# A change to a kernel

A Trainium2 kernel in Tile for eight cores. Each change is traced through the code before it is run; then its result is given, and at the end why.

## The inputs

From the reference program:

~~~python
kernel_name = 'mk_xattn_ffn_d1_seqx_r4_665f51'
~~~

The reference program's inputs, by name, type and shape, before any split over the cores:

~~~text
x: bfloat16 [16, 256, 256]
ctx_1024: bfloat16 [16, 256, 256]
L0_xattn_Wq: bfloat16 [256, 256]
L0_xattn_bq: bfloat16 [256]
L0_xattn_Wk: bfloat16 [256, 256]
L0_xattn_bk: bfloat16 [256]
L0_xattn_Wv: bfloat16 [256, 256]
L0_xattn_bv: bfloat16 [256]
L0_ffn_Wg: bfloat16 [256, 8]
L0_ffn_W1: bfloat16 [8, 256, 1024]
L0_ffn_b1: bfloat16 [8, 1024]
L0_ffn_W2: bfloat16 [8, 1024, 256]
L0_ffn_b2: bfloat16 [8, 256]
~~~

## The kernel

This version passes the check below.

~~~python
import concourse.bass as bass
import concourse.tile as tile
from concourse import mybir
from concourse.masks import make_identity
BF = mybir.dt.bfloat16
F32 = mybir.dt.float32
I32 = mybir.dt.int32
ALU = mybir.AluOpType
ACT = mybir.ActivationFunctionType
AX = mybir.AxisListType
NT = 4
D = 256
NE = 8
FF = 1024
NJ = 8
KSEL = 1024
IC = 3
ITERS = 8
NC_ = 8
CAP = 96
EARLY = 4
BLOCKS = ((0, 2), (1, 3))
GROUPS = [list(range(8))]
def input_shard_spec():
    c = ("core_a", "core_b", "hbm")
    return {"x": (c, None, None), "ctx_1024": (c, None, None)}
def kernel(tc, ins, outs):
    nc = tc.nc
    x, ctx = ins["x"], ins["ctx_1024"]
    out = outs[0]
    with (
        tc.sbuf_pool(name="const", bufs=1) as cp,
        tc.sbuf_pool(name="work", bufs=2) as wp,
        tc.psum_pool(name="ps", bufs=1) as pp,
    ):
        xs = cp.tile([128, NT, D], BF, name="xs")
        cs = cp.tile([128, NT, D], BF, name="cs")
        wq = cp.tile([128, 2, D], BF, name="wq")
        wk = cp.tile([128, 2, D], BF, name="wk")
        wv = cp.tile([128, 2, D], BF, name="wv")
        bq = cp.tile([128, 2], BF, name="bq")
        bk = cp.tile([128, 2], BF, name="bk")
        bvb = cp.tile([128, D], BF, name="bvb")
        wg = cp.tile([128, 2, NE], BF, name="wg")
        b1 = cp.tile([128, NE, NJ], BF, name="b1")
        b2 = cp.tile([NE, D], BF, name="b2")
        w1 = [cp.tile([128, 2, FF], BF, name=f"w1_{e}") for e in range(NE)]
        w2 = [cp.tile([128, NJ, D], BF, name=f"w2_{e}") for e in range(NE)]
        nc.scalar.preload_act_table_set("natural_log_exp_and_others")
        warm = cp.tile([128, 512], BF, name="warm")
        nc.vector.memset(warm[:], 0.0)
        eps = cp.tile([128, 1], F32, name="eps")
        nc.vector.memset(eps[:], 1e-5)
        nc.sync.dma_start(out=xs[:].rearrange("p (b s) d -> p b s d", s=2), in_=x.rearrange("b (p s) d -> p b s d", s=2))
        nc.scalar.dma_start(out=cs[:].rearrange("p (b s) d -> p b s d", s=2), in_=ctx.rearrange("b (p s) d -> p b s d", s=2))
        nc.sync.dma_start(out=wk[:], in_=ins["L0_xattn_Wk"].rearrange("(k p) e -> p k e", p=128))
        nc.scalar.dma_start(out=wq[:], in_=ins["L0_xattn_Wq"].rearrange("(k p) e -> p k e", p=128))
        nc.sync.dma_start(out=bk[:], in_=ins["L0_xattn_bk"].rearrange("(p m) -> p m", m=2))
        nc.scalar.dma_start(out=bq[:], in_=ins["L0_xattn_bq"].rearrange("(p m) -> p m", m=2))
        nc.sync.dma_start(out=wv[:], in_=ins["L0_xattn_Wv"].rearrange("(k p) e -> p k e", p=128))
        nc.sync.dma_start(out=wg[:], in_=ins["L0_ffn_Wg"].rearrange("(k p) e -> p k e", p=128))
        nc.sync.dma_start(out=bvb[:], in_=ins["L0_xattn_bv"][:].unsqueeze(0).broadcast_to((128, D)))
        nc.sync.dma_start(out=b1[:], in_=ins["L0_ffn_b1"].rearrange("e (p j) -> p e j", j=NJ))
        nc.sync.dma_start(out=b2[:], in_=ins["L0_ffn_b2"][:, :])
        def load_expert(e, parts, after=None):
            w1v = ins["L0_ffn_W1"][e].rearrange("(k p) f -> p k f", p=128)
            w2v = ins["L0_ffn_W2"][e].rearrange("(p j) d -> p j d", j=NJ)
            ds = []
            if parts == 1:
                ds.append(nc.sync.dma_start(out=w1[e][:], in_=w1v))
                ds.append(nc.sync.dma_start(out=w2[e][:], in_=w2v))
            else:
                for k in range(2):
                    ds.append(nc.sync.dma_start(out=w1[e][:, k], in_=w1v[:, k]))
                for k in range(2):
                    ds.append(nc.sync.dma_start(out=w2[e][:, 4 * k:4 * k + 4], in_=w2v[:, 4 * k:4 * k + 4]))
            if after is not None:
                for d in ds:
                    tc.add_manual_dep(d.ins, after.ins.name,
                                      mybir.DependencyInfo(mybir.DependencyClass.Sync, mybir.DependencyReason.DATA))
        for e in range(EARLY):
            load_expert(e, 1)
        ident = cp.tile([128, 128], BF, name="ident")
        make_identity(nc, ident[:])
        ones_b = cp.tile([128, 128], BF, name="ones_b")
        nc.gpsimd.memset(ones_b[:], 1.0)
        upper = cp.tile([128, 128], BF, name="upper")
        nc.gpsimd.affine_select(out=upper[:], in_=ones_b[:], pattern=[[1, 128]], compare_op=ALU.is_gt,
                                fill=0.0, base=0, channel_multiplier=-1)
        iota1 = cp.tile([128, CAP], BF, name="iota1")
        nc.gpsimd.iota(iota1[:], pattern=[[1, CAP]], base=1, channel_multiplier=0, allow_small_or_imprecise_dtypes=True)
        pc = cp.tile([128, NE], I32, name="pc")
        nc.gpsimd.iota(pc[:], pattern=[[-1, NE]], base=0, channel_multiplier=1)
        rem = cp.tile([128, NE], I32, name="rem")
        nc.vector.tensor_scalar(rem[:], pc[:], 7, None, op0=ALU.bitwise_and)
        mask8 = cp.tile([128, NE], BF, name="mask8")
        nc.vector.tensor_scalar(mask8[:], rem[:], 0, None, op0=ALU.is_equal)
        cvec = cp.tile([128, 1], F32, name="cvec")
        nc.vector.tensor_scalar(cvec[:], rem[:, 0:1], 1, None, op0=ALU.add)
        steps = cp.tile([128, ITERS], F32, name="steps")
        for i in range(ITERS):
            nc.gpsimd.memset(steps[:, i:i + 1], 2.0 * float(NC_ + 1) ** -(i + 1))
        def pst(dt=F32, tag="mm", bufs=None):
            n = 512 if dt == F32 else 1024
            return pp.tile([128, n], dt, name=tag, tag=tag, bufs=bufs or {"mm": 3, "hid": 3, "tr": 1, "sm": 1}[tag])
        with tc.manual_schedule(engines={mybir.EngineType.PE, mybir.EngineType.Activation, mybir.EngineType.DVE}):
            wps = pst(tag="mm")
            for i in range(7):
                nc.tensor.matmul(wps[:], lhsT=warm[:, 0:128], rhs=warm[:], start=True, stop=True)
            def stats(src, b):
                mv = wp.tile([128, 2, 2], F32, name="mv", bufs=4)
                for s in range(2):
                    st = wp.tile([128, 6], F32, name="st", bufs=4)
                    nc.vector.bn_stats(st[:], src[:, 2 * b + s, :])
                    nc.vector.bn_aggr(mv[:, s, :], st[:])
                r = wp.tile([128, 2], F32, name="rstd", bufs=4)
                nc.scalar.activation(r[:], mv[:, :, 1], ACT.Ln, bias=eps[:])
                nc.scalar.activation(r[:], r[:], ACT.Exp, scale=-0.5)
                return mv, r
            def apply(src, dst, b, mv, r):
                for s in range(2):
                    nc.vector.tensor_scalar(dst[:, 2 * b + s, :], src[:, 2 * b + s, :], mv[:, s, 0:1], r[:, s:s + 1],
                                            op0=ALU.subtract, op1=ALU.mult)
            def transpose_pair(src, dstT, b, copy, tag):
                ps = pst(BF, tag)
                v = ps[:].rearrange("p (k c) -> p k c", k=2)
                for k in range(2):
                    for s in range(2):
                        nc.tensor.transpose(v[:, k, s * 128:s * 128 + 128], src[:, 2 * b + s, k * 128:(k + 1) * 128], ident[:])
                copy(dstT[:, :, b * 256:(b + 1) * 256], v[:, :, 0:256])
            xn = cp.tile([128, NT, D], BF, name="xn")
            xnT = cp.tile([128, 2, 512], BF, name="xnT")
            ctxT = cp.tile([128, 2, 512], BF, name="ctxT")
            KT = cp.tile([128, 2, 512], BF, name="KT")
            QT = cp.tile([128, 2, 512], BF, name="QT")
            V = cp.tile([128, NT, D], BF, name="V")
            xb = cp.tile([128, NT, D], BF, name="xb")
            x1 = cp.tile([128, NT, D], F32, name="x1")
            y = cp.tile([128, NT, D], BF, name="y")
            yT = cp.tile([128, 2, 512], BF, name="yT")
            def stat(src, b):
                mv = wp.tile([128, 2, 2], F32, name="mv", bufs=4)
                for s in range(2):
                    st = wp.tile([128, 6], F32, name="st", bufs=4)
                    nc.vector.bn_stats(st[:], src[:, 2 * b + s, :])
                    nc.vector.bn_aggr(mv[:, s, :], st[:])
                return mv
            def rstd_ln(mv):
                r = wp.tile([128, 2], F32, name="rstd", bufs=4)
                nc.scalar.activation(r[:], mv[:, :, 1], ACT.Ln, bias=eps[:])
                return r
            def rstd_exp(r):
                nc.scalar.activation(r[:], r[:], ACT.Exp, scale=-0.5)
            def tpair(src, b, tag):
                ps = pst(BF, tag)
                v = ps[:].rearrange("p (k c) -> p k c", k=2)
                for k in range(2):
                    for s in range(2):
                        nc.tensor.transpose(v[:, k, s * 128:s * 128 + 128], src[:, 2 * b + s, k * 128:(k + 1) * 128], ident[:])
                return v[:, :, 0:256]
            bkf = cp.tile([128, 2], F32, name="bkf")
            bqf = cp.tile([128, 2], F32, name="bqf")
            bqs = cp.tile([128, 2], F32, name="bqs")
            nc.gpsimd.tensor_copy(bkf[:], bk[:])
            nc.gpsimd.tensor_copy(bqf[:], bq[:])
            nc.gpsimd.tensor_scalar(bqs[:], bqf[:], 0.0625, None, op0=ALU.mult)
            sq = cp.tile([128, 2, NE], BF, name="sq")
            nc.gpsimd.tensor_tensor(sq[:], wg[:], wg[:], op=ALU.mult)
            wgr = cp.tile([128, 2, NE, NE], BF, name="wgr")
            nc.gpsimd.tensor_copy(wgr[:], wg[:].unsqueeze(3).broadcast_to((128, 2, NE, NE)))
            for t in range(NT):
                nc.gpsimd.tensor_tensor(xb[:, t, :], xs[:, t, :], bvb[:], op=ALU.add)
            def stat2(src, b, engs="vv"):
                mv = wp.tile([128, 2, 2], F32, name="mv", bufs=4)
                sts = []
                for s in range(2):
                    st = wp.tile([128, 6], F32, name="st", bufs=4)
                    nc.vector.bn_stats(st[:], src[:, 2 * b + s, :])
                    sts.append(st)
                for s in range(2):
                    nc.vector.bn_aggr(mv[:, s, :], sts[s][:])
                return mv
            def fill(n):
                ps = pst(tag="sm")
                for i in range(n):
                    nc.tensor.matmul(ps[:], lhsT=warm[:, 0:128], rhs=warm[:], start=True, stop=True)
            mv0 = stat2(xs, 0)
            r0 = rstd_ln(mv0)
            rstd_exp(r0)
            cps = [tpair(cs, 0, "tr"), tpair(cs, 1, "sm")]
            nc.scalar.copy(ctxT[:, :, 0:256], cps[0])
            mv1 = stat2(xs, 1)
            apply(xs, xn, 0, mv0, r0)
            r1 = rstd_ln(mv1)
            rstd_exp(r1)
            nc.scalar.copy(ctxT[:, :, 256:512], cps[1])
            xps = [tpair(xn, 0, "hid")]
            apply(xs, xn, 1, mv1, r1)
            nc.vector.tensor_copy(xnT[:, :, 0:256], xps[0])
            xps.append(tpair(xn, 1, "hid"))
            nc.vector.tensor_copy(xnT[:, :, 256:512], xps[1])
            for m in range(2):
                ps = pst(tag="mm")
                for k in range(2):
                    nc.tensor.matmul(ps[:], lhsT=wk[:, k, m::2], rhs=ctxT[:, k, :], start=(k == 0), stop=(k == 1))
                nc.scalar.activation(KT[:, m, :], ps[:], ACT.Identity, bias=bkf[:, m:m + 1])
            for m in range(2):
                ps = pst(tag=("hid", "mm")[m])
                for k in range(2):
                    nc.tensor.matmul(ps[:], lhsT=wq[:, k, m::2], rhs=xnT[:, k, :], start=(k == 0), stop=(k == 1))
                if m == 0:
                    nc.scalar.activation(QT[:, m, :], ps[:], ACT.Identity, bias=bqs[:, m:m + 1], scale=0.0625)
                else:
                    nc.vector.tensor_scalar(QT[:, m, :], ps[:], bqf[:, m:m + 1], 0.0625, op0=ALU.add, op1=ALU.mult)
            vps = []
            for b in range(2):
                ps = pst(tag="mm")
                vps.append(ps)
                for s in range(2):
                    t = 2 * b + s
                    for k in range(2):
                        nc.tensor.matmul(ps[:, s * D:(s + 1) * D], lhsT=ctxT[:, k, t * 128:(t + 1) * 128], rhs=wv[:, k, :],
                                         start=(k == 0), stop=(k == 1))
            rps = pst(tag="tr")
            for k in range(2):
                nc.tensor.matmul(rps[:, 0:NE], lhsT=ones_b[:], rhs=sq[:, k, :], start=(k == 0), stop=(k == 1))
            nc.scalar.copy(V[:, 0:2, :].rearrange("p a d -> p (a d)"), vps[0][:])
            rng = cp.tile([128, 1], F32, name="rng")
            nc.vector.reduce_max(rng[:], rps[:, 0:NE], axis=AX.X)
            nc.vector.tensor_scalar(rng[:], rng[:], 16.5 * 16.5, 1e-12, op0=ALU.mult, op1=ALU.add)
            P = [wp.tile([128, 2, 256], BF, name="P", bufs=2) for b in range(2)]
            sm = [wp.tile([128, 2], F32, name="sm", bufs=2) for b in range(2)]
            scv = []
            for b in range(2):
                sc = pst(tag="hid")
                v = sc[:].rearrange("p (s c) -> p s c", s=2)
                scv.append(v)
                for s in range(2):
                    t = 2 * b + s
                    for k in range(2):
                        nc.tensor.matmul(v[:, s, :], lhsT=QT[:, k, t * 128:(t + 1) * 128], rhs=KT[:, k, b * 256:(b + 1) * 256],
                                         start=(k == 0), stop=(k == 1))
            fill(4)
            for b in range(2):
                for s in range(2):
                    nm = wp.tile([128, 1], F32, name="nm", bufs=4)
                    nc.vector.reduce_max(nm[:], scv[b][:, s, :], axis=AX.X, negate=True)
                    nc.scalar.activation(P[b][:, s, :], scv[b][:, s, :], ACT.Exp, bias=nm[:], accum_out=sm[b][:, s:s + 1])
            nc.vector.tensor_copy(V[:, 2:4, :].rearrange("p a d -> p (a d)"), vps[1][:])
            rix = []
            for b in range(2):
                r = wp.tile([128, 2], F32, name="ri", bufs=2)
                rix.append(r)
            PT = []
            for b in range(2):
                pT = pst(BF, ("tr", "sm")[b])
                pv = pT[:].rearrange("p (k c) -> p k c", k=2)
                for s in range(2):
                    for k in range(2):
                        nc.tensor.transpose(pv[:, k, s * 128:s * 128 + 128], P[b][:, s, k * 128:(k + 1) * 128], ident[:])
                PTx = wp.tile([128, 2, 256], BF, name="PT", bufs=2)
                (nc.vector.tensor_copy if b == 0 else nc.scalar.copy)(PTx[:], pv[:, :, 0:256])
                nc.vector.reciprocal(rix[b][:], sm[b][:])
                PT.append(PTx)
            nc.scalar.activation(rng[:], rng[:], ACT.Ln)
            nc.scalar.activation(rng[:], rng[:], ACT.Exp, scale=0.5)
            avp = []
            for b in range(2):
                a_ = pst(tag="mm")
                avp.append(a_)
                for s in range(2):
                    for k in range(2):
                        nc.tensor.matmul(a_[:, s * D:(s + 1) * D], lhsT=PT[b][:, k, s * 128:(s + 1) * 128], rhs=V[:, b * 2 + k, :],
                                         start=(k == 0), stop=(k == 1))
            fill(9)
            mvy = [wp.tile([128, 2, 2], F32, name="mvy", bufs=2) for b in range(2)]
            ry = []
            for b in range(2):
                st = wp.tile([128, 6], F32, name="st", bufs=4)
                sums = wp.tile([128, 1], F32, name="sums", bufs=2)
                nmean = wp.tile([128, 1], F32, name="nmean", bufs=2)
                sqj = wp.tile([128, D], BF, name="sqj", bufs=2)
                for s in (1, 0):
                    t = 2 * b + s
                    nc.vector.scalar_tensor_tensor(x1[:, t, :], avp[b][:, s * D:(s + 1) * D], rix[b][:, s:s + 1], xb[:, t, :],
                                                   op0=ALU.mult, op1=ALU.add, **({"accum_out": sums[:]} if s else {}))
                    if s == 1:
                        nc.vector.tensor_scalar(nmean[:], sums[:], -1.0 / D, None, op0=ALU.mult)
                        nc.vector.tensor_scalar(mvy[b][:, 1, 0:1], sums[:], 1.0 / D, None, op0=ALU.mult)
                        nc.scalar.activation(sqj[:], x1[:, t, :], ACT.Square, bias=nmean[:], scale=1.0, accum_out=sums[:])
                nc.vector.bn_stats(st[:], x1[:, 2 * b, :])
                nc.vector.bn_aggr(mvy[b][:, 0, :], st[:])
                r = wp.tile([128, 2], F32, name="rstd", bufs=4)
                nc.scalar.activation(r[:, 1:2], sums[:], ACT.Ln, bias=eps[:], scale=1.0 / D)
                nc.scalar.activation(r[:, 0:1], mvy[b][:, 0, 1:2], ACT.Ln, bias=eps[:])
                rstd_exp(r)
                ry.append(r)
            tc.keep_in_program_order(nc.scalar.preload_act_table_set("gelu_and_others"))
            csteps = cp.tile([128, ITERS], F32, name="csteps")
            los = cp.tile([128, ITERS + 1], F32, name="los")
            cand0 = cp.tile([128, 1], F32, name="cand0")
            lps = [pst(tag="hid") for b in range(2)]
            lt_ps = pst(tag="hid")
            lt = lt_ps[:, 0:NT * NE].rearrange("p (t e) -> p t e", e=NE)
            lmine = cp.tile([NE * NE, 512], F32, name="lmine")
            ltok = cp.tile([128, NT, NE], F32, name="ltok")
            for b, s, eng in ((0, 1, nc.gpsimd), (0, 0, nc.vector), (1, 1, nc.gpsimd), (1, 0, nc.vector)):
                eng.tensor_scalar(y[:, 2 * b + s, :], x1[:, 2 * b + s, :], mvy[b][:, s, 0:1], ry[b][:, s:s + 1],
                                  op0=ALU.subtract, op1=ALU.mult)
            nc.gpsimd.tensor_scalar(steps[:], steps[:], rng[:], None, op0=ALU.mult)
            nc.gpsimd.tensor_scalar(csteps[:], steps[:], cvec[:], None, op0=ALU.mult)
            nc.gpsimd.tensor_scalar(los[:, 0:1], rng[:], -1.0, None, op0=ALU.mult)
            nc.gpsimd.tensor_tensor(cand0[:], csteps[:, 0:1], los[:, 0:1], op=ALU.add)
            for b in range(2):
                tv = tpair(y, b, ("tr", "sm")[b])
                nc.vector.tensor_copy(yT[:, :, b * 256:(b + 1) * 256], tv)
                for k in range(2):
                    nc.tensor.matmul(lps[b][0:NE * NE, 0:256], lhsT=wgr[:, k].rearrange("p e c -> p (e c)"),
                                     rhs=yT[:, k, b * 256:(b + 1) * 256], start=(k == 0), stop=(k == 1))
                nc.scalar.copy(lmine[:, b * 256:(b + 1) * 256], lps[b][0:NE * NE, 0:256])
            for t in range(NT):
                for k in range(2):
                    nc.tensor.matmul(lt[:, t, :], lhsT=yT[:, k, t * 128:(t + 1) * 128], rhs=wg[:, k, :], start=(k == 0), stop=(k == 1))
            nc.vector.tensor_copy(ltok[:], lt)
            lexp = cp.tile([128, 256], F32, name="lexp")
            ysh = cp.tile([128, NT, D], BF, name="ysh")
            lsh = cp.tile([128, NT, NE], F32, name="lsh")
            with tc.collective(replica_groups=GROUPS, shared_outs=[lexp[:], ysh[:], lsh[:]], sems=3) as cc:
                s0, s1, s2 = cc.sems
                i0 = cc.remote_dma_broadcast_einops(lexp[:], lmine[:], remote_sem=s0, rearrange="R (S c) (j f) -> S (R j c) f",
                                                    sizes={"j": 2, "c": 8})
                i2 = cc.remote_dma_broadcast_einops(lsh[:], ltok[:], remote_sem=s2, rearrange="R (S j) t e -> S (R j) t e")
                i1 = cc.remote_dma_broadcast_einops(ysh[:], y[:], remote_sem=s1, rearrange="R (S j) t d -> S (R j) t d")
                cc.wait_inc(s0, i0, acquire=[lexp[:]])
                cc.wait_inc(s2, i2, acquire=[lsh[:]])
                cc.wait_inc(s1, i1, acquire=[ysh[:]])
            cand = [cand0]
            def search(i):
                junk = wp.tile([128, 256], BF, name="junk")
                cnt = wp.tile([128, 1], F32, name="cnt")
                cnt8 = wp.tile([128, NE], BF, name="cnt8")
                ge = wp.tile([128, NE], F32, name="ge")
                kk = wp.tile([128, 1], F32, name="kk")
                first = nc.vector.tensor_scalar(junk[:], lexp[:], cand[0][:], None, op0=ALU.is_ge, op1=ALU.add, accum_out=cnt[:])
                nc.vector.tensor_scalar(cnt8[:], mask8[:], cnt[:], None, op0=ALU.mult)
                tot = pst(tag="sm")
                nc.tensor.matmul(tot[:, 0:NE], lhsT=ones_b[:], rhs=cnt8[:], start=True, stop=True)
                if i + 1 < ITERS:
                    base = wp.tile([128, 1], F32, name="base")
                    nc.vector.tensor_tensor(base[:], los[:, i:i + 1], csteps[:, i + 1:i + 2], op=ALU.add)
                nc.vector.tensor_scalar(ge[:], tot[:, 0:NE], KSEL - 0.5, None, op0=ALU.is_ge, op1=ALU.add, accum_out=kk[:])
                if i + 1 < ITERS:
                    c = wp.tile([128, 1], F32, name="cand")
                    nc.vector.scalar_tensor_tensor(c[:], kk[:], steps[:, i:i + 1], base[:], op0=ALU.mult, op1=ALU.add)
                    cand[0] = c
                nc.vector.scalar_tensor_tensor(los[:, i + 1:i + 2], kk[:], steps[:, i:i + 1], los[:, i:i + 1], op0=ALU.mult, op1=ALU.add)
                return first
            def share(i, name):
                thr = cp.tile([128, NE, 1], F32, name=name)
                with tc.collective(replica_groups=GROUPS, shared_outs=[thr[:]], sems=1) as cc:
                    (s,) = cc.sems
                    n = cc.remote_dma_broadcast_einops(thr[:], los[:, i:i + 1], remote_sem=s, repeat="R p f -> S p R f")
                    cc.wait_inc(s, n, acquire=[thr[:]])
                return thr
            def gates(l, thr, name, dt):
                m = cp.tile([128, NT, NE], dt, name=name)
                i = nc.vector.tensor_tensor(m[:], l[:], thr[:].rearrange("p e o -> p (e o)").unsqueeze(1).broadcast_to((128, NT, NE)), op=ALU.is_ge)
                return m, i
            hid0 = cp.tile([128, NJ, 512], BF, name="hid0")
            o0 = cp.tile([128, NT, D], BF, name="o0")
            def dense():
                for j in range(NJ):
                    ps = pst(tag="hid")
                    for k in range(2):
                        nc.tensor.matmul(ps[:], lhsT=w1[0][:, k, j::NJ], rhs=yT[:, k, :], start=(k == 0), stop=(k == 1))
                        if k == 1:
                            nc.scalar.activation(hid0[:, j, :], ps[:], ACT.Gelu, bias=b1[:, 0, j:j + 1])
                        yield 2
                for h in range(2):
                    o = pst()
                    for s in range(2):
                        t = 2 * h + s
                        for j in range(NJ):
                            nc.tensor.matmul(o[:, s * D:(s + 1) * D], lhsT=hid0[:, j, t * 128:(t + 1) * 128], rhs=w2[0][:, j, :],
                                             start=(j == 0), stop=(j == NJ - 1))
                            if s == 1 and j == NJ - 1:
                                nc.scalar.copy(o0[:, 2 * h:2 * h + 2, :].rearrange("p s d -> p (s d)"), o[:])
                            yield 1
            dgen = dense()
            def adv(n):
                while n > 0:
                    c = next(dgen, None)
                    if c is None:
                        return
                    n -= c
            G = cp.tile([128, NT, NE], F32, name="G")
            G0 = cp.tile([128, NT], F32, name="G0")
            adv(18)
            gate = search(0)
            load_expert(4, 2, gate)
            adv(11)
            search(1)
            adv(11)
            search(2)
            thr_c = share(IC, "thr_c")
            adv(11)
            search(3)
            mc, gate = gates(lsh, thr_c, "mc", BF)
            load_expert(5, 2, gate)
            load_expert(6, 2, gate)
            adv(11)
            pos = pst(tag="tr")
            pv = pos[:, 0:NT * NE].rearrange("p (t e) -> p t e", e=NE)
            nc.tensor.matmul(pos[:, 0:NT * NE], lhsT=upper[:], rhs=mc[:].rearrange("p t e -> p (t e)"), start=True, stop=False)
            nc.tensor.matmul(pos[:, 2 * NE:4 * NE], lhsT=ones_b[:], rhs=mc[:, 0:2, :].rearrange("p t e -> p (t e)"), start=False, stop=True)
            psel = cp.tile([128, NT, NE], F32, name="psel")
            nc.vector.scalar_tensor_tensor(psel[:], pv, 1.0, mc[:], op0=ALU.add, op1=ALU.mult)
            nc.scalar.activation(G[:], lsh[:], ACT.Tanh, scale=0.5)
            nc.vector.tensor_scalar(G[:], G[:], 0.5, 0.5, op0=ALU.mult, op1=ALU.add)
            nc.scalar.activation(G0[:], ltok[:, :, 0], ACT.Tanh, scale=0.5)
            nc.gpsimd.tensor_scalar(G0[:], G0[:], 0.5, 0.5, op0=ALU.mult, op1=ALU.add)
            thr_f = [None]
            Gm = cp.tile([128, NT, NE], F32, name="Gm")
            gT = cp.tile([NE, NT, 128], BF, name="gT")
            x1s = cp.tile([128, NT, D], BF, name="x1s")
            def final_gates():
                thr = thr_f[0]
                m, gate = gates(lsh, thr, "mf", F32)
                load_expert(7, 2, gate)
                nc.vector.tensor_tensor(Gm[:], m[:], G[:], op=ALU.mult)
                Gmb = cp.tile([128, NT, NE], BF, name="Gmb")
                nc.vector.tensor_copy(Gmb[:], Gm[:])
                gps = pst(BF, "tr")
                for t in range(NT):
                    nc.tensor.transpose(gps[0:NE, t * 128:(t + 1) * 128], Gmb[:, t, :], ident[:])
                nc.vector.tensor_copy(gT[:], gps[0:NE, 0:512].rearrange("p (t c) -> p t c", t=NT))
            def send_x1():
                thr = thr_f[0]
                g0 = cp.tile([128, NT], F32, name="g0")
                nc.vector.scalar_tensor_tensor(g0[:], ltok[:, :, 0], thr[:, 0, :], G0[:], op0=ALU.is_ge, op1=ALU.mult)
                x1b = cp.tile([128, NT, D], BF, name="x1b")
                for t in range(NT):
                    nc.vector.scalar_tensor_tensor(x1b[:, t, :], o0[:, t, :], g0[:, t:t + 1], x1[:, t, :], op0=ALU.mult, op1=ALU.add)
                with tc.collective(replica_groups=GROUPS, shared_outs=[x1s[:]], sems=1) as cc:
                    (s,) = cc.sems
                    n = cc.remote_dma_broadcast_einops(x1s[:], x1b[:], remote_sem=s, rearrange="R (S j) t d -> S (R j) t d")
                    cc.wait_inc(s, n, acquire=[x1s[:]])
            acc = [None, None]
            res = cp.tile([128, 2, 2, D], BF, name="res")
            every = [cp.tile([128, 8, 2, D], BF, name=f"every{i}") for i in range(2)]
            def gather(bi, e):
                sel = wp.tile([128, 2, CAP], BF, name="sel", bufs=5)
                for i, t in enumerate(BLOCKS[bi]):
                    nc.vector.tensor_scalar(sel[:, i, :], iota1[:], psel[:, t, e:e + 1], None, op0=ALU.is_equal)
                g = pst()
                for k in range(2):
                    for i, t in enumerate(BLOCKS[bi]):
                        nc.tensor.matmul(g[:, k * CAP:(k + 1) * CAP], lhsT=ysh[:, t, k * 128:(k + 1) * 128], rhs=sel[:, i, :],
                                         start=(i == 0), stop=(i == 1))
                ys = wp.tile([128, 2, CAP], BF, name="ys", bufs=3)
                nc.vector.tensor_copy(ys[:].rearrange("p k c -> p (k c)"), g[:, 0:2 * CAP])
                return sel, ys
            def ffn1(e, ys, hid, qs):
                for q in qs:
                    ps = pst(tag="hid")
                    for i in range(2):
                        j = 2 * q + i
                        for k in range(2):
                            nc.tensor.matmul(ps[:, i * CAP:(i + 1) * CAP], lhsT=w1[e][:, k, j::NJ], rhs=ys[:, k, :],
                                             start=(k == 0), stop=(k == 1))
                    for i in range(2):
                        j = 2 * q + i
                        nc.scalar.activation(hid[:, j, :], ps[:, i * CAP:(i + 1) * CAP], ACT.Gelu, bias=b1[:, e, j:j + 1])
            def ffn2(e, hid):
                o = pst()
                for j in range(NJ):
                    nc.tensor.matmul(o[0:CAP, 0:D], lhsT=hid[:, j, :], rhs=w2[e][:, j, :], start=(j == 0), stop=(j == NJ - 1))
                os_ = wp.tile([CAP, D], BF, name="os", bufs=5)
                nc.vector.tensor_copy(os_[:], o[0:CAP, 0:D])
                return os_
            def scale_sel(bi, e, sel):
                sg = wp.tile([128, 2, CAP], BF, name="sg", bufs=4)
                for i, t in enumerate(BLOCKS[bi]):
                    nc.gpsimd.tensor_scalar(sg[:, i, :], sel[:, i, :], Gm[:, t, e:e + 1], None, op0=ALU.mult)
                return sg
            def seltr(sg):
                ps = pst(BF, "tr")
                for i in range(2):
                    nc.tensor.transpose(ps[0:CAP, i * 128:(i + 1) * 128], sg[:, i, :], ident[:])
                sT = wp.tile([CAP, 256], BF, name="sT", bufs=4)
                nc.vector.tensor_copy(sT[:], ps[0:CAP, 0:256])
                return sT
            def combine(bi, e, sT, os_, last):
                if acc[bi] is None:
                    acc[bi] = pst(tag="sm")
                    for i, t in enumerate(BLOCKS[bi]):
                        nc.tensor.matmul(acc[bi][:, i * D:(i + 1) * D], lhsT=gT[:, t, :], rhs=b2[:], start=(i == 0), stop=False,
                                         skip_group_check=True)
                for i in range(2):
                    nc.tensor.matmul(acc[bi][:, i * D:(i + 1) * D], lhsT=sT[:, i * 128:(i + 1) * 128], rhs=os_[:], start=False, stop=last,
                                     skip_group_check=True)
            def finish(bi):
                for i, t in enumerate(BLOCKS[bi]):
                    nc.vector.tensor_tensor(res[:, bi, i, :], acc[bi][:, i * D:(i + 1) * D], x1s[:, t, :], op=ALU.add)
                with tc.collective(replica_groups=GROUPS, shared_outs=[every[bi][:]], sems=1) as cc:
                    (s,) = cc.sems
                    n = cc.remote_dma_broadcast_einops(every[bi][:].rearrange("p r i d -> p r (i d)"), res[:, bi].rearrange("p i d -> p (i d)"),
                                                       remote_sem=s, repeat="R p f -> S p R f")
                    cc.wait_inc(s, n, acquire=[every[bi][:]])
                ov = out.rearrange("(r b) (sc j s) d -> r j sc b s d", b=2, sc=8, j=16)
                for sc in range(8):
                    for b in range(2):
                        eng = nc.sync
                        eng.dma_start(out=ov[:, :, sc, b, bi, :], in_=every[bi][:, sc, b, :])
            units = [(bi, e) for bi in range(2) for e in range(1, NE)]
            n = len(units)
            sel, ys, hid, os_, sg, sT = ({} for _ in range(6))
            def gather_u(u):
                if u < n:
                    sel[u], ys[u] = gather(*units[u])
            def ffn1_u(u, qs):
                if u < n:
                    if u not in hid:
                        hid[u] = wp.tile([128, NJ, CAP], BF, name="hids", bufs=3)
                    ffn1(units[u][1], ys[u], hid[u], qs)
            def ffn2_u(u):
                if 0 <= u < n:
                    os_[u] = ffn2(units[u][1], hid[u])
            def sg_u(u):
                if u < n:
                    sg[u] = scale_sel(*units[u], sel[u])
            def combine_u(u):
                bi, e = units[u]
                combine(bi, e, sT[u], os_[u], last=(e == NE - 1))
                if e == NE - 1:
                    finish(bi)
            def seltr_u(u):
                if u < n:
                    sT[u] = seltr(sg[u])
            search(4)
            gather_u(0)
            adv(100)
            ffn1_u(0, (0, 1))
            search(5)
            gather_u(1)
            ffn1_u(0, (2, 3))
            ffn1_u(1, (0, 1))
            search(6)
            gather_u(2)
            ffn1_u(1, (2, 3))
            ffn2_u(0)
            search(7)
            thr_f[0] = share(ITERS, "thr_f")
            ffn1_u(2, (0, 1))
            gather_u(3)
            ffn1_u(2, (2, 3))
            ffn2_u(1)
            final_gates()
            sg_u(0)
            sg_u(1)
            send_x1()
            sg_u(2)
            nxt = 0
            for u in range(3, n + 2):
                ffn1_u(u, (0, 1))
                gather_u(u + 1)
                sg_u(u)
                if nxt <= u - 2 and nxt not in sT:
                    seltr_u(nxt)
                ffn1_u(u, (2, 3))
                if u > 3:
                    pass
                ffn2_u(u - 1)
                for _ in range(2):
                    if nxt <= u - 2:
                        if nxt not in sT:
                            seltr_u(nxt)
                        combine_u(nxt)
                        nxt += 1
                seltr_u(nxt)
~~~

## The check

Each version is built for the chip and then run in the instruction-level simulator with its race detector on. The run must end, and the outputs must be finite and agree with the reference within bounds. A version can fail by a data race, a semaphore race, a deadlock, NaN or inf, wrong values, a read of memory that it has not written, or a refusal by the build. The simulator fills memory that was never written with NaN and refuses most reads of bytes that still belong to an earlier tile. Tile gives a tile its slot at its first write; tiles of one tag take their slots in the order in which the code first writes them, while other ready work may be reordered; a deadlock over slots is found when the kernel is built. The race detector takes semaphore waits and drains, with what follows from them, as order. Queue order serves between TensorE's matmuls and transposes, except in the row-tile case below; on another engine it does not order a compute instruction's write after an earlier compute instruction's read, whatever the distance. It also counts as data races, when nothing orders them, two engines on one PSUM bank and 32-partition quadrant, reads included; two matmuls from different row tiles of one tiling mode into one bank and quadrant; and two Pool instructions in which different Q7 cores both read or both write the same 16 partitions, the cores being counted from each operand's start partition. A wait on an engine's compute instruction covers its earlier compute instructions. Most reads of SBUF or PSUM bytes last written under another tensor's name are refused, padding included.

## Change 1, to the kernel above

~~~diff
--- before.py
+++ after.py
@@ -91,12 +91,6 @@
         nc.gpsimd.iota(iota1[:], pattern=[[1, CAP]], base=1, channel_multiplier=0, allow_small_or_imprecise_dtypes=True)
         pc = cp.tile([128, NE], I32, name="pc")
         nc.gpsimd.iota(pc[:], pattern=[[-1, NE]], base=0, channel_multiplier=1)
-        rem = cp.tile([128, NE], I32, name="rem")
-        nc.vector.tensor_scalar(rem[:], pc[:], 7, None, op0=ALU.bitwise_and)
-        mask8 = cp.tile([128, NE], BF, name="mask8")
-        nc.vector.tensor_scalar(mask8[:], rem[:], 0, None, op0=ALU.is_equal)
-        cvec = cp.tile([128, 1], F32, name="cvec")
-        nc.vector.tensor_scalar(cvec[:], rem[:, 0:1], 1, None, op0=ALU.add)
         steps = cp.tile([128, ITERS], F32, name="steps")
         for i in range(ITERS):
             nc.gpsimd.memset(steps[:, i:i + 1], 2.0 * float(NC_ + 1) ** -(i + 1))
@@ -203,7 +197,10 @@
                 ps = pst(tag="mm")
                 for k in range(2):
                     nc.tensor.matmul(ps[:], lhsT=wk[:, k, m::2], rhs=ctxT[:, k, :], start=(k == 0), stop=(k == 1))
-                nc.scalar.activation(KT[:, m, :], ps[:], ACT.Identity, bias=bkf[:, m:m + 1])
+                if m == 0:
+                    nc.scalar.activation(KT[:, m, :], ps[:], ACT.Identity, bias=bkf[:, m:m + 1])
+                else:
+                    nc.vector.tensor_scalar(KT[:, m, :], ps[:], bkf[:, m:m + 1], None, op0=ALU.add)
             for m in range(2):
                 ps = pst(tag=("hid", "mm")[m])
                 for k in range(2):
@@ -212,6 +209,18 @@
                     nc.scalar.activation(QT[:, m, :], ps[:], ACT.Identity, bias=bqs[:, m:m + 1], scale=0.0625)
                 else:
                     nc.vector.tensor_scalar(QT[:, m, :], ps[:], bqf[:, m:m + 1], 0.0625, op0=ALU.add, op1=ALU.mult)
+            P = [wp.tile([128, 2, 256], BF, name="P", bufs=2) for b in range(2)]
+            sm = [wp.tile([128, 2], F32, name="sm", bufs=2) for b in range(2)]
+            scv = []
+            for b in range(2):
+                sc = pst(tag="hid")
+                v = sc[:].rearrange("p (s c) -> p s c", s=2)
+                scv.append(v)
+                for s in range(2):
+                    t = 2 * b + s
+                    for k in range(2):
+                        nc.tensor.matmul(v[:, s, :], lhsT=QT[:, k, t * 128:(t + 1) * 128], rhs=KT[:, k, b * 256:(b + 1) * 256],
+                                         start=(k == 0), stop=(k == 1))
             vps = []
             for b in range(2):
                 ps = pst(tag="mm")
@@ -221,36 +230,26 @@
                     for k in range(2):
                         nc.tensor.matmul(ps[:, s * D:(s + 1) * D], lhsT=ctxT[:, k, t * 128:(t + 1) * 128], rhs=wv[:, k, :],
                                          start=(k == 0), stop=(k == 1))
-            rps = pst(tag="tr")
+            rps = pst(tag="hid")
             for k in range(2):
                 nc.tensor.matmul(rps[:, 0:NE], lhsT=ones_b[:], rhs=sq[:, k, :], start=(k == 0), stop=(k == 1))
-            nc.scalar.copy(V[:, 0:2, :].rearrange("p a d -> p (a d)"), vps[0][:])
             rng = cp.tile([128, 1], F32, name="rng")
-            nc.vector.reduce_max(rng[:], rps[:, 0:NE], axis=AX.X)
-            nc.vector.tensor_scalar(rng[:], rng[:], 16.5 * 16.5, 1e-12, op0=ALU.mult, op1=ALU.add)
-            P = [wp.tile([128, 2, 256], BF, name="P", bufs=2) for b in range(2)]
-            sm = [wp.tile([128, 2], F32, name="sm", bufs=2) for b in range(2)]
-            scv = []
-            for b in range(2):
-                sc = pst(tag="hid")
-                v = sc[:].rearrange("p (s c) -> p s c", s=2)
-                scv.append(v)
-                for s in range(2):
-                    t = 2 * b + s
-                    for k in range(2):
-                        nc.tensor.matmul(v[:, s, :], lhsT=QT[:, k, t * 128:(t + 1) * 128], rhs=KT[:, k, b * 256:(b + 1) * 256],
-                                         start=(k == 0), stop=(k == 1))
-            fill(4)
-            for b in range(2):
-                for s in range(2):
-                    nm = wp.tile([128, 1], F32, name="nm", bufs=4)
-                    nc.vector.reduce_max(nm[:], scv[b][:, s, :], axis=AX.X, negate=True)
-                    nc.scalar.activation(P[b][:, s, :], scv[b][:, s, :], ACT.Exp, bias=nm[:], accum_out=sm[b][:, s:s + 1])
-            nc.vector.tensor_copy(V[:, 2:4, :].rearrange("p a d -> p (a d)"), vps[1][:])
+            nms = []
+            for b in range(2):
+                nm = wp.tile([128, 2], F32, name="nm", bufs=2)
+                nms.append(nm)
+                nc.vector.reduce_max(nm[:], scv[b], axis=AX.X, negate=True)
+                for s in range(2):
+                    nc.scalar.activation(P[b][:, s, :], scv[b][:, s, :], ACT.Exp, bias=nm[:, s:s + 1], accum_out=sm[b][:, s:s + 1])
+            nc.vector.tensor_copy(V[:, 0:2, :].rearrange("p a d -> p (a d)"), vps[0][:])
             rix = []
             for b in range(2):
                 r = wp.tile([128, 2], F32, name="ri", bufs=2)
                 rix.append(r)
+            rem = cp.tile([128, NE], I32, name="rem")
+            mask8 = cp.tile([128, NE], BF, name="mask8")
+            cvec = cp.tile([128, 1], F32, name="cvec")
+            fill(2)
             PT = []
             for b in range(2):
                 pT = pst(BF, ("tr", "sm")[b])
@@ -259,11 +258,18 @@
                     for k in range(2):
                         nc.tensor.transpose(pv[:, k, s * 128:s * 128 + 128], P[b][:, s, k * 128:(k + 1) * 128], ident[:])
                 PTx = wp.tile([128, 2, 256], BF, name="PT", bufs=2)
-                (nc.vector.tensor_copy if b == 0 else nc.scalar.copy)(PTx[:], pv[:, :, 0:256])
+                nc.vector.tensor_copy(PTx[:], pv[:, :, 0:256])
+                if b == 0:
+                    nc.vector.reduce_max(rng[:], rps[:, 0:NE], axis=AX.X)
+                    nc.vector.tensor_scalar(rng[:], rng[:], 16.5 * 16.5, 1e-12, op0=ALU.mult, op1=ALU.add)
                 nc.vector.reciprocal(rix[b][:], sm[b][:])
                 PT.append(PTx)
+            nc.scalar.copy(V[:, 2:4, :].rearrange("p a d -> p (a d)"), vps[1][:])
             nc.scalar.activation(rng[:], rng[:], ACT.Ln)
             nc.scalar.activation(rng[:], rng[:], ACT.Exp, scale=0.5)
+            nc.vector.tensor_scalar(rem[:], pc[:], 7, None, op0=ALU.bitwise_and)
+            nc.vector.tensor_scalar(mask8[:], rem[:], 0, None, op0=ALU.is_equal)
+            nc.vector.tensor_scalar(cvec[:], rem[:, 0:1], 1, None, op0=ALU.add)
             avp = []
             for b in range(2):
                 a_ = pst(tag="mm")
@@ -286,7 +292,6 @@
                                                    op0=ALU.mult, op1=ALU.add, **({"accum_out": sums[:]} if s else {}))
                     if s == 1:
                         nc.vector.tensor_scalar(nmean[:], sums[:], -1.0 / D, None, op0=ALU.mult)
-                        nc.vector.tensor_scalar(mvy[b][:, 1, 0:1], sums[:], 1.0 / D, None, op0=ALU.mult)
                         nc.scalar.activation(sqj[:], x1[:, t, :], ACT.Square, bias=nmean[:], scale=1.0, accum_out=sums[:])
                 nc.vector.bn_stats(st[:], x1[:, 2 * b, :])
                 nc.vector.bn_aggr(mvy[b][:, 0, :], st[:])
@@ -295,6 +300,8 @@
                 nc.scalar.activation(r[:, 0:1], mvy[b][:, 0, 1:2], ACT.Ln, bias=eps[:])
                 rstd_exp(r)
                 ry.append(r)
+                nc.scalar.activation(nmean[:], nmean[:], ACT.Identity, scale=r[:, 1:2])
+                nc.scalar.activation(y[:, 2 * b + 1, :], x1[:, 2 * b + 1, :], ACT.Identity, bias=nmean[:], scale=r[:, 1:2])
             tc.keep_in_program_order(nc.scalar.preload_act_table_set("gelu_and_others"))
             csteps = cp.tile([128, ITERS], F32, name="csteps")
             los = cp.tile([128, ITERS + 1], F32, name="los")
@@ -304,9 +311,9 @@
             lt = lt_ps[:, 0:NT * NE].rearrange("p (t e) -> p t e", e=NE)
             lmine = cp.tile([NE * NE, 512], F32, name="lmine")
             ltok = cp.tile([128, NT, NE], F32, name="ltok")
-            for b, s, eng in ((0, 1, nc.gpsimd), (0, 0, nc.vector), (1, 1, nc.gpsimd), (1, 0, nc.vector)):
-                eng.tensor_scalar(y[:, 2 * b + s, :], x1[:, 2 * b + s, :], mvy[b][:, s, 0:1], ry[b][:, s:s + 1],
-                                  op0=ALU.subtract, op1=ALU.mult)
+            for b in range(2):
+                nc.vector.tensor_scalar(y[:, 2 * b, :], x1[:, 2 * b, :], mvy[b][:, 0, 0:1], ry[b][:, 0:1],
+                                        op0=ALU.subtract, op1=ALU.mult)
             nc.gpsimd.tensor_scalar(steps[:], steps[:], rng[:], None, op0=ALU.mult)
             nc.gpsimd.tensor_scalar(csteps[:], steps[:], cvec[:], None, op0=ALU.mult)
             nc.gpsimd.tensor_scalar(los[:, 0:1], rng[:], -1.0, None, op0=ALU.mult)
@@ -317,7 +324,7 @@
                 for k in range(2):
                     nc.tensor.matmul(lps[b][0:NE * NE, 0:256], lhsT=wgr[:, k].rearrange("p e c -> p (e c)"),
                                      rhs=yT[:, k, b * 256:(b + 1) * 256], start=(k == 0), stop=(k == 1))
-                nc.scalar.copy(lmine[:, b * 256:(b + 1) * 256], lps[b][0:NE * NE, 0:256])
+                (nc.vector.tensor_copy if b == 0 else nc.scalar.copy)(lmine[:, b * 256:(b + 1) * 256], lps[b][0:NE * NE, 0:256])
             for t in range(NT):
                 for k in range(2):
                     nc.tensor.matmul(lt[:, t, :], lhsT=yT[:, k, t * 128:(t + 1) * 128], rhs=wg[:, k, :], start=(k == 0), stop=(k == 1))
@@ -335,26 +342,28 @@
                 cc.wait_inc(s2, i2, acquire=[lsh[:]])
                 cc.wait_inc(s1, i1, acquire=[ysh[:]])
             cand = [cand0]
-            def search(i):
+            cur = {}
+            def search_a(i):
                 junk = wp.tile([128, 256], BF, name="junk")
-                cnt = wp.tile([128, 1], F32, name="cnt")
-                cnt8 = wp.tile([128, NE], BF, name="cnt8")
-                ge = wp.tile([128, NE], F32, name="ge")
-                kk = wp.tile([128, 1], F32, name="kk")
+                cnt = wp.tile([128, 1], BF, name="cnt")
                 first = nc.vector.tensor_scalar(junk[:], lexp[:], cand[0][:], None, op0=ALU.is_ge, op1=ALU.add, accum_out=cnt[:])
-                nc.vector.tensor_scalar(cnt8[:], mask8[:], cnt[:], None, op0=ALU.mult)
                 tot = pst(tag="sm")
-                nc.tensor.matmul(tot[:, 0:NE], lhsT=ones_b[:], rhs=cnt8[:], start=True, stop=True)
+                nc.tensor.matmul(tot[:, 0:NE], lhsT=cnt[:].broadcast_to((128, 128)), rhs=mask8[:], start=True, stop=True)
                 if i + 1 < ITERS:
                     base = wp.tile([128, 1], F32, name="base")
                     nc.vector.tensor_tensor(base[:], los[:, i:i + 1], csteps[:, i + 1:i + 2], op=ALU.add)
-                nc.vector.tensor_scalar(ge[:], tot[:, 0:NE], KSEL - 0.5, None, op0=ALU.is_ge, op1=ALU.add, accum_out=kk[:])
+                    cur["base"] = base
+                cur["tot"] = tot
+                return first
+            def search_b(i):
+                ge = wp.tile([128, NE], F32, name="ge")
+                kk = wp.tile([128, 1], F32, name="kk")
+                nc.vector.tensor_scalar(ge[:], cur["tot"][:, 0:NE], KSEL - 0.5, None, op0=ALU.is_ge, op1=ALU.add, accum_out=kk[:])
                 if i + 1 < ITERS:
                     c = wp.tile([128, 1], F32, name="cand")
-                    nc.vector.scalar_tensor_tensor(c[:], kk[:], steps[:, i:i + 1], base[:], op0=ALU.mult, op1=ALU.add)
+                    nc.vector.scalar_tensor_tensor(c[:], kk[:], steps[:, i:i + 1], cur["base"][:], op0=ALU.mult, op1=ALU.add)
                     cand[0] = c
                 nc.vector.scalar_tensor_tensor(los[:, i + 1:i + 2], kk[:], steps[:, i:i + 1], los[:, i:i + 1], op0=ALU.mult, op1=ALU.add)
-                return first
             def share(i, name):
                 thr = cp.tile([128, NE, 1], F32, name=name)
                 with tc.collective(replica_groups=GROUPS, shared_outs=[thr[:]], sems=1) as cc:
@@ -395,20 +404,27 @@
                     n -= c
             G = cp.tile([128, NT, NE], F32, name="G")
             G0 = cp.tile([128, NT], F32, name="G0")
-            adv(18)
-            gate = search(0)
+            adv(13)
+            gate = search_a(0)
             load_expert(4, 2, gate)
-            adv(11)
-            search(1)
-            adv(11)
-            search(2)
+            adv(9)
+            search_b(0)
+            search_a(1)
+            adv(9)
+            search_b(1)
+            search_a(2)
+            adv(9)
+            search_b(2)
             thr_c = share(IC, "thr_c")
-            adv(11)
-            search(3)
+            search_a(3)
+            adv(9)
+            search_b(3)
+            search_a(4)
+            adv(9)
             mc, gate = gates(lsh, thr_c, "mc", BF)
             load_expert(5, 2, gate)
             load_expert(6, 2, gate)
-            adv(11)
+            search_b(4)
             pos = pst(tag="tr")
             pv = pos[:, 0:NT * NE].rearrange("p (t e) -> p t e", e=NE)
             nc.tensor.matmul(pos[:, 0:NT * NE], lhsT=upper[:], rhs=mc[:].rearrange("p t e -> p (t e)"), start=True, stop=False)
@@ -537,20 +553,22 @@
             def seltr_u(u):
                 if u < n:
                     sT[u] = seltr(sg[u])
-            search(4)
+            search_a(5)
             gather_u(0)
             adv(100)
+            search_b(5)
+            search_a(6)
             ffn1_u(0, (0, 1))
-            search(5)
             gather_u(1)
+            search_b(6)
+            search_a(7)
             ffn1_u(0, (2, 3))
             ffn1_u(1, (0, 1))
-            search(6)
+            search_b(7)
+            thr_f[0] = share(ITERS, "thr_f")
             gather_u(2)
             ffn1_u(1, (2, 3))
             ffn2_u(0)
-            search(7)
-            thr_f[0] = share(ITERS, "thr_f")
             ffn1_u(2, (0, 1))
             gather_u(3)
             ffn1_u(2, (2, 3))
~~~

### Trace

1. The diff, in order.
- Setup: `rem`, `mask8`, `cvec` leave the start of the kernel.
- `KT` for m=1 moves from ScalarE to VectorE (`mm` bank, `bkf`).
- The score block (`P`, `sm`, `sc` in `hid`) moves ahead of the V matmuls.
- `rps` goes from tag `tr` to `hid`; the `rng` arithmetic moves later.
- `nm` becomes [128,2], bufs=2, one reduce per b. V copies swap engines. `fill(4)` becomes `fill(2)`.
- `PTx` copies both go to VectorE; `rem`, `mask8`, `cvec` are written after them.
- `mvy[b][:, 1, 0:1]` is no longer written; y for s=1 is made on ScalarE from `nmean` and `r`; the Pool y writes go.
- `lmine` b=0 is copied by VectorE.
- `search` splits into `search_a`/`search_b`; `cnt` becomes bf16 and is the broadcast stationary operand; `cnt8` goes.
- `adv` counts and the call positions change; `share(ITERS)` comes earlier.

2. Do the `hid` slots (3) close in the new order? First writes: xps0 s0, xps1 s1, Q0 s2, sc0 s0, sc1 s1, rps s2, lps0 s0, lps1 s1, lt s2. sc0 needs the VectorE copy of xps0, which stands earlier. rps needs the ScalarE read of Q0, also earlier. lps0 needs the exps of b=0; lt needs `reduce_max(rng[:], rps[:, 0:NE]...)`, issued in the b=0 trip of the PT loop. Every release stands ahead of the claim in program order.

3. `mm` (3): wps s0, K0 s1, K1 s2, Q1 s0, V0 s1, V1 s2, avp0 s0, avp1 s1. V0 waits for the ScalarE read of K0, V1 for the new VectorE read of K1. avp1 needs the VectorE copy of `vps[0]`, which precedes the PT loop. The next `mm` tile needs `vps[1]`, copied by ScalarE before the avp matmuls. `tr` has cps0, pT0, y0; `sm` has cps1, fill, pT1, fill, y1, the tots. Each but the fills, which nothing reads, has its reader before the next writer. No cycle.

4. Do the three in-order streams wait on each other? VectorE: KT1, QT1, nm b0, nm b1, V0 copy, PT0, rng, recip, PT1. nm b1 needs only PE's sc1. ScalarE: KT0, QT0, exps b0, exps b1, V1 copy, rng Ln. PE: K, Q, scores, V, rps, fill, transposes, avp. PT0's transposes need the b=0 exps, which need nm b0. All of it runs forward. avp b=0 reads V rows 0 and 1 and b=1 reads 2 and 3; both copies precede them.

5. `nc.vector.reduce_max(nm[:], scv[b], ...)`: input [128,2,256], reduced over the last axis, gives [128,2], one maximum per s as before. `bias=nm[:, s:s + 1]` picks the right one. VectorE's read and ScalarE's reads of one bank are joined through nm, a true dependency; the V bank copies have one reader each. No PSUM collision arises.

6. KT1: `tensor_scalar(KT[:, m, :], ps[:], bkf[:, m:m + 1], None, op0=ALU.add)` has one PSUM tensor input plus an fp32 pointer scalar and writes SBUF bf16. This is legal, and the Pool write of `bkf` stands earlier. The value equals Identity plus bias.

7. The moved `rem`, `mask8`, `cvec`: who reads them earlier? `csteps` on Pool reads `cvec` and stands after; `mask8` is first read in `search_a(0)`. `pc` comes from the Pool iota far above. Written before every read.

8. The unwritten `mvy[b][:, 1, :]`: the new y loop reads `mvy[b][:, 0, 0:1]`, and the Ln reads `mvy[b][:, 0, 1:2]`, both from `bn_aggr` into `[:, 0, :]`. Nothing reads row 1, so no NaN is reached.

9. y for s=1: `nmean` is -mean. The Square reads it as bias; then Identity with scale `r[:, 1:2]` makes -mean·rstd in place, and y = rstd·x1 - mean·rstd, the same normalised value. In `r`, column 1 comes from `sums`/D through Ln and Exp. The in-place write after the Square's read and the following pointer read are on ScalarE; both touch pool tiles that the framework tracks, so semaphores are made. `nmean` has 2 slots for 2 trips. Identity with Ln and Exp: the Trainium skill, "ScalarE: Activation LUTs", has cheap fillers in every set, and the gelu preload comes after.

10. y readers: `tpair(y, b)` reads rows 2b (VectorE) and 2b+1 (ScalarE), both written before. The broadcast of y stands later still.

11. The count: `lexp` has 256 columns, so `cnt` is an integer 0..256. bf16 holds each exactly, 256 being a power of two. The Vector datapath computes in fp32, so only the final value is rounded. Matmul: lhsT `cnt[:].broadcast_to((128, 128))` is [K=128, M=128] with step 0, and rhs `mask8` [128,8]. Out[m,n] = sum over p of cnt[p]·mask8[p,n], equal to ones^T·(mask8·cnt). Both are bf16, and step 0 is a source repeat. Could the builder refuse a bf16 `accum_out`? The printed lines show only fp32 ones, and the Trainium skill does not say that this is refused. This remains an exposure.

12. Search order: a0; b0,a1; b1,a2; b2, share(3), a3; b3,a4; b4; a5; b5,a6; b6,a7; b7, share(8). Trip 0: a0 uses `cand0` and makes base = los[0]+csteps[1]; b0 makes cand from `cur["base"]` and writes los[1]. Middle: a3's base reads los[3], written by b2. Last: a7 makes no base, b7 writes los[8]. share(IC) sends column 3, complete after b2; share(8) follows b7. `tot` in `sm` (1 slot): b(i) reads before a(i+1) writes. After b7 the next `sm` tile is `acc`.

13. Dense: yields are 2 for 16 half-steps, then 1 for 32, 64 in all. After adv 13, 9, 9, 9, 9, 9 the totals are 14, 24, 33, 42, 51, 60. `gather_u(0)` takes an `mm` slot while dense h=1 is open; h=0 has been copied, so 3 slots suffice. adv(100) ends it. Matmuls in between go to other banks, so no `has_written` bits of the open group are cleared.

14. Pipeline tail: `ys` has 3 bufs; `gather_u(3)` reuses u=0's, whose ffn1 is complete in order. `sel` has 5, with 4 taken before `sg_u(0)`. `final_gates` still follows the share of thr_f, and `thr_f[0]` is set before it.

15. Forecast: slots, order, values and written bytes all close. The riskiest new access is the bf16 `cnt` from `accum_out` read at step 0 by the matmul; the count limit of 256 and the tracked tile `cnt` close its value and order, leaving only an unseen builder check. A pass is expected.

Verdict before the run: it passes the check (chance of passing: 74 in 100).

### Result

The version passed the check.

## Why change 1 passed

A near version deadlocked:

~~~text
concourse.bass_interp.DeadlockException: Deadlock detected!
Tile tr_319 (needed by I-320, InstMatmult from kernel.py::259) is waiting for a slot of tag 'tr' (without tag= or offset=, a tile's tag is its name) of pool 'ps' (bufs=1); all of that tag's slots are held by tr_298.
If the tiles on a line above must be live at the same time, raise bufs= for their tag or give some of them another tag.
Core 0, ins I-321, InstMatmult from kernel.py::259 deadlocked waiting for instruction I-320, InstMatmult from kernel.py::259 to start in instruction I-321
[cut]
~~~

From that version to this one:

~~~diff
--- before.py
+++ after.py
@@ -231,5 +231,5 @@
                         nc.tensor.matmul(ps[:, s * D:(s + 1) * D], lhsT=ctxT[:, k, t * 128:(t + 1) * 128], rhs=wv[:, k, :],
                                          start=(k == 0), stop=(k == 1))
-            rps = pst(tag="tr")
+            rps = pst(tag="hid")
             for k in range(2):
                 nc.tensor.matmul(rps[:, 0:NE], lhsT=ones_b[:], rhs=sq[:, k, :], start=(k == 0), stop=(k == 1))
~~~

The easiest place to break was the slot that `rps` holds. The change moves its only reader, `nc.vector.reduce_max(rng[:], rps[:, 0:NE], axis=AX.X)`, into the b=0 trip of the PT loop, after `nc.vector.tensor_copy(PTx[:], pv[:, :, 0:256])`. That copy waits for transposes into `pT = pst(BF, ("tr", "sm")[b])`, and `tr` has one slot.

The near version kept `rps = pst(tag="tr")`. Its message says `tr_319`, needed by the matmult I-320, waits for the slot held by `tr_298`. The message names no variables, but by the diff's line numbers line 259 is the transpose in the PT loop, whose `tr` tile is `pT` of b=0, and the `tr` tile first written just before it is `rps`. The transposes wait for `reduce_max`, which stands behind the copy in VectorE's kept order, and the copy waits for the transposes. In the kernel before the change, `reduce_max` followed the `rps` matmuls with only a ScalarE copy between, ahead of that copy into `PTx`, so the slot came free.

With `rps = pst(tag="hid")`, the three-slot ring runs xps0, xps1, Q0, sc0, sc1, `rps`, lps0, lps1, lt. `rps` takes Q0's slot, released by the `QT` activation. Its own slot is next claimed by `lt_ps`, well after `reduce_max`. The rule, one slot per live tile of a tag, comes from the message and the code's `bufs`.

The trace in hindsight. The forecast was right. Step 2 decided it: it lists nine `hid` tiles over three slots and places `reduce_max` before `lt`'s claim. Step 3 completes it by leaving only cps0, pT0 and y0 on `tr` in that stretch, and step 4 by showing PT0 ahead of rng on VectorE. The recounted dense totals (14, 24, 33, 42, 51, 60 of 64) hold. The result settles step 11's doubt, a guess about an unseen builder check: a bf16 `accum_out` and the step-0 stationary operand are accepted and give values within bounds. It says nothing about the chip, which is not run.

To carry over. When a PSUM tile's reader is moved later on an engine whose order is kept, list the tiles of its tag and check that no instruction ahead of the reader waits for the next tile to claim that slot.
